# Rebalanced unit assignments and a reordered prologue and first feed-forward step in a hand-synchronised cross-attention plus FFN kernel

A Trainium2 kernel in raw Bass, reviewed for correctness before it was run.

## The reference

~~~python
import numpy as np
import jax
import jax.numpy as jnp
def _softmax(x, axis=-1):
    return jax.nn.softmax(x, axis=axis)
def _gelu(x):
    return jax.nn.gelu(x, approximate=True)
def _silu(x):
    return jax.nn.silu(x)
def _sigmoid(x):
    return jax.nn.sigmoid(x)
def _layernorm(x, axis=-1, eps=1e-05):
    m = jnp.mean(x, axis=axis, keepdims=True)
    v = jnp.var(x, axis=axis, keepdims=True)
    return (x - m) / jnp.sqrt(v + eps)
def _scatter_add(tgt, idx, src, axis=0):
    return tgt.at[idx].add(src)
def _segment_sum(src, seg, n):
    return jax.ops.segment_sum(src, seg, n)
kernel_name = 'mk_xattn_ffn_d1_seqx_r4_76f07a'
def setup_inputs(seed: int=0):
    np.random.seed(seed)
    _w = jnp.asarray
    def _rec_inputs():
        import jax
        import jax.numpy as jnp
        _rk = jax.random.key(seed)
        x = 7.22e-05 + 1 * jax.random.normal(jax.random.fold_in(_rk, 1), (4, 1024, 256), jnp.float32)
        _lenS = 1024 - jax.random.randint(jax.random.fold_in(_rk, 7), (4,), 0, max(1, 1024 // 4) + 1, jnp.int32)
        _lenS2 = 77 - jax.random.randint(jax.random.fold_in(_rk, 8), (4,), 0, max(1, 77 // 4) + 1, jnp.int32)
        _ctx_1024P = jax.random.normal(jax.random.fold_in(_rk, 11), (4, 16, 256), jnp.float32)
        _ctx_1024c = jax.random.dirichlet(jax.random.fold_in(_rk, 511), 0.3 * jnp.ones((16,), jnp.float32), (4, 77))
        _ctx_1024t = jnp.einsum('bsk,bkd->bsd', _ctx_1024c, _ctx_1024P)
        _ctx_1024t = _ctx_1024t * jax.lax.rsqrt(jnp.mean(jnp.square(_ctx_1024t)) + 1e-12) * 0.953939
        ctx_1024 = 4.13588e-05 + 0.999923 * (_ctx_1024t + 0.3 * jax.random.normal(jax.random.fold_in(_rk, 611), (4, 77, 256), jnp.float32))
        return (x, ctx_1024)
    x, ctx_1024 = _rec_inputs()
    def _L0_xattn_setup():
        import jax, jax.numpy as jnp
        import numpy as np
        H = 16
        D_MODEL = 256
        D_K = D_MODEL // H
        key = jax.random.key(seed)
        ks = jax.random.split(key, 11)
        B, S = (4, 512)
        scale_in = 1.0 / np.sqrt(D_MODEL)
        inp = {'q': jax.random.normal(ks[0], (B, S, D_MODEL), jnp.float32), 'k': jax.random.normal(ks[1], (B, S, D_MODEL), jnp.float32), 'v': jax.random.normal(ks[2], (B, S, D_MODEL), jnp.float32), 'Wq': jax.random.normal(ks[3], (D_MODEL, D_MODEL), jnp.float32) * scale_in, 'bq': jnp.zeros((D_MODEL,), jnp.float32), 'Wk': jax.random.normal(ks[4], (D_MODEL, D_K), jnp.float32) * scale_in, 'bk': jnp.zeros((D_K,), jnp.float32), 'Wv': jax.random.normal(ks[5], (D_MODEL, D_K), jnp.float32) * scale_in, 'bv': jnp.zeros((D_K,), jnp.float32), 'Wo': jax.random.normal(ks[6], (D_MODEL, D_MODEL), jnp.float32) * scale_in, 'bo': jnp.zeros((D_MODEL,), jnp.float32)}
        return inp
    _L0_xattn_all = _L0_xattn_setup()
    _L0_xattn_in = {k: v for k, v in _L0_xattn_all.items() if k in ('Wq', 'bq', 'Wk', 'bk', 'Wv', 'bv', 'Wo', 'bo')}
    del _L0_xattn_all
    def _L0_ffn_setup():
        import jax, jax.numpy as jnp
        import numpy as np
        HIDDEN = 256
        INTER = 1024
        key = jax.random.key(seed)
        k1, k2, k3, k4, k5 = jax.random.split(key, 5)
        hidden_states = jax.random.normal(k1, (4, 512, HIDDEN), dtype=jnp.float32)
        W1 = jax.random.normal(k2, (HIDDEN, INTER), dtype=jnp.float32) * (1.0 / np.sqrt(HIDDEN))
        b1 = jax.random.normal(k3, (INTER,), dtype=jnp.float32) * 0.02
        W2 = jax.random.normal(k4, (INTER, HIDDEN), dtype=jnp.float32) * (1.0 / np.sqrt(INTER))
        b2 = jax.random.normal(k5, (HIDDEN,), dtype=jnp.float32) * 0.02
        return {'hidden_states': hidden_states, 'W1': W1, 'b1': b1, 'W2': W2, 'b2': b2}
    _L0_ffn_all = _L0_ffn_setup()
    _L0_ffn_in = {k: v for k, v in _L0_ffn_all.items() if k in ('W1', 'b1', 'W2', 'b2')}
    del _L0_ffn_all
    return {'x': x, 'ctx_1024': ctx_1024, 'L0_xattn_Wq': _L0_xattn_in['Wq'], 'L0_xattn_bq': _L0_xattn_in['bq'], 'L0_xattn_Wk': _L0_xattn_in['Wk'], 'L0_xattn_bk': _L0_xattn_in['bk'], 'L0_xattn_Wv': _L0_xattn_in['Wv'], 'L0_xattn_bv': _L0_xattn_in['bv'], 'L0_xattn_Wo': _L0_xattn_in['Wo'], 'L0_xattn_bo': _L0_xattn_in['bo'], 'L0_ffn_W1': _L0_ffn_in['W1'], 'L0_ffn_b1': _L0_ffn_in['b1'], 'L0_ffn_W2': _L0_ffn_in['W2'], 'L0_ffn_b2': _L0_ffn_in['b2']}
def reference(x, ctx_1024, L0_xattn_Wq, L0_xattn_bq, L0_xattn_Wk, L0_xattn_bk, L0_xattn_Wv, L0_xattn_bv, L0_xattn_Wo, L0_xattn_bo, L0_ffn_W1, L0_ffn_b1, L0_ffn_W2, L0_ffn_b2):
    import jax
    import jax.numpy as jnp
    def _L0_xattn_ref(q, k, v, Wq, bq, Wk, bk, Wv, bv, Wo, bo):
        import jax, jax.numpy as jnp
        import numpy as np
        H = 16
        D_MODEL = 256
        D_K = D_MODEL // H
        B, S, _ = q.shape
        qh = (q @ Wq + bq).reshape(B, S, H, D_K).transpose(0, 2, 1, 3)
        kh = k @ Wk + bk
        vh = v @ Wv + bv
        scores = jnp.einsum('bhqd,bkd->bhqk', qh, kh) / jnp.sqrt(jnp.float32(D_K))
        p = jax.nn.softmax(scores, axis=-1)
        out = jnp.einsum('bhqk,bkd->bhqd', p, vh)
        out = out.transpose(0, 2, 1, 3).reshape(B, S, H * D_K)
        return out @ Wo + bo
    def _L0_ffn_ref(hidden_states, W1, b1, W2, b2):
        import jax, jax.numpy as jnp
        import numpy as np
        HIDDEN = 256
        INTER = 1024
        h = jax.nn.relu(jnp.einsum('bsh,hi->bsi', hidden_states, W1) + b1)
        return jnp.einsum('bsi,ih->bsh', h, W2) + b2
    x = x + _L0_xattn_ref(_layernorm(x, axis=-1), ctx_1024, ctx_1024, L0_xattn_Wq, L0_xattn_bq, L0_xattn_Wk, L0_xattn_bk, L0_xattn_Wv, L0_xattn_bv, L0_xattn_Wo, L0_xattn_bo)
    x = x + _L0_ffn_ref(_layernorm(x, axis=-1), L0_ffn_W1, L0_ffn_b1, L0_ffn_W2, L0_ffn_b2)
    return x
_drawn_inputs = setup_inputs
def setup_inputs(seed=0):
    import zlib
    import numpy as np
    out = dict(_drawn_inputs(seed))
    spreads = {'L0_xattn_bq': (0.0, 0.326),
     'L0_xattn_bk': (0.0, 0.8),
     'L0_xattn_bv': (0.0, 0.1),
     'L0_xattn_bo': (0.0, 0.1)}
    factors = {'L0_ffn_b1': 5.297, 'L0_ffn_b2': 3.77}
    for name, (base, spread) in spreads.items():
        noise = np.random.default_rng([zlib.crc32(name.encode()), seed]).standard_normal(out[name].shape)
        drawn = base * np.exp(spread * noise) if base else spread * noise
        out[name] = jnp.asarray(drawn.astype(out[name].dtype))
    for name, factor in factors.items():
        out[name] = (out[name] * factor).astype(out[name].dtype)
    return out
~~~

## The kernel before

This version passed the check below.

Parts that the change does not touch are left out, as marked.

~~~python
import concourse.bass as bass
from concourse import mybir
from contextlib import ExitStack
F32 = mybir.dt.float32
F32R = mybir.dt.float32r
ALU = mybir.AluOpType
ACT = mybir.ActivationFunctionType
AX = mybir.AxisListType
P = 128
NB, SEQ, D = 4, 1024, 256
KEYS = 77
HEADS, DH = 16, 16
FF = 1024
BLK = 512
NT = BLK // P
NBLK = NB * SEQ // BLK
BLK_PER_B = SEQ // BLK
KC = D // P
FC = FF // P
HH = P // DH
HALVES = HEADS // HH
GH = HH // 2
SROW = HH * KEYS
GROUPS = HEADS // GH
GD = GH * DH
GROW = GH * KEYS
PC = -(-SROW // P)
PW = PC * P
PAIRS = 3
UNITS = HALVES * NT
SCALE = float(DH) ** -0.5
EPS = 1e-5
HI, LO = 0, 1
POOL_UNITS = (1, 3, 5)
POOL_UNITS_0 = tuple(range(7))
STAT_UNITS = (1, 3, 5, 6)
POOL_HIDDEN = (3, 6)
WARM_CTX, WARM_CTXT, WARM_ROWS_0, WARM_SCORES, WARM_ROWS, WARM_ROWS2 = 9, 5, 6, 8, 4, 14
PASSES = ((HI, HI), (LO, HI), (HI, LO))
def xattn_ffn(nc, x, ctx, Wq, bq, Wk, bk, Wv, bv, Wo, bo, W1, b1, W2, b2, out):
    x_blk = x.rearrange("b (c t p) d -> (b c) p t d", t=NT, p=P)
    out_blk = out.rearrange("b (c t p) d -> (b c) p t d", t=NT, p=P)
    stack = ExitStack()
    def sb(name, shape, dt=F32):
        return stack.enter_context(nc.sbuf_tensor(name, shape, dt))
    def sem(name):
        return stack.enter_context(nc.semaphore(name))
    def f(ap):
        return ap.bitcast(F32)
    with stack:
# ... lines 51 to 96 left out
        with ExitStack() as early:
            def tmp(name, shape):
                return early.enter_context(nc.sbuf_tensor(name, shape, F32))
# ... lines 100 to 112 left out
        s_ps = stack.enter_context(nc.psum_tensor("s_ps", [P, 4, 512], F32))
        t_ps = stack.enter_context(nc.psum_tensor("t_ps", [P, 2, 512], F32))
        g_ps = stack.enter_context(nc.psum_tensor("g_ps", [P, 2, 512], F32))
        def subT(ffn, k):
            ps = t_ps if ffn or k % 2 == 0 else g_ps
            return ps[:, :, :].rearrange("p a b -> p (a b)")[:, 0:PW]
        kv_loaded, wk_loaded = sem("kv_loaded"), sem("wk_loaded")
        kv_bias_loaded, bias_loaded, ffn_bias_loaded = sem("kv_bias_loaded"), sem("bias_loaded"), sem("ffn_bias_loaded")
        wq_loaded, wo_loaded = sem("wq_loaded"), sem("wo_loaded")
        w1_loaded, w2_loaded = sem("w1_loaded"), sem("w2_loaded")
        x_loaded, out_stored = sem("x_loaded"), sem("out_stored")
        setup_pool, setup_dve, setup_act, setup_pe = (sem(f"setup_{e}") for e in ("pool", "dve", "act", "pe"))
        wk_repeated, v_rows_made = sem("wk_repeated"), sem("v_rows_made")
        w_hi, w_lo, w_lo_pool = sem("w_hi"), sem("w_lo"), sem("w_lo_pool")
        stats_done = [sem(f"stats{n}_done") for n in (1, 2)]
        aggr_done = [sem(f"aggr{n}_done") for n in (1, 2)]
        nmean_done = [sem(f"nmean{n}_done") for n in (1, 2)]
        lnv_done = [sem(f"lnv{n}_done") for n in (1, 2)]
        rstd_done = [sem(f"rstd{n}_done") for n in (1, 2)]
        refined = [sem(f"refined{n}") for n in (1, 2)]
        xn_done, xn2_done = sem("xn_done"), sem("xn2_done")
        xb_done, x2b_done = sem("xb_done"), sem("x2b_done")
# ... lines 135 to 144 left out
        h_ps, h_hi, hf_done, h_lo = sem("h_ps"), sem("h_hi"), sem("hf_done"), sem("h_lo")
        h_hi_pool = sem("h_hi_pool")
        y_ps, out_done = sem("y_ps"), sem("out_done")
        block = stack.enter_context(nc.Block())
        w1_pieces = [(w1_raw[:, c, h * 512:(h + 1) * 512], w1[:, HI, c, h * 512:(h + 1) * 512],
                      w1[:, LO, c, h * 512:(h + 1) * 512], w1_loaded) for c in range(KC) for h in range(2)]
        w2_pieces = [(w2_raw[:, c:c + 2, :], w2[:, HI, c:c + 2, :], w2[:, LO, c:c + 2, :], w2_loaded)
                     for c in range(0, FC, 2)]
        pieces = w1_pieces + w2_pieces
        assert len(pieces) == UNITS
        def group_part(g):
            a = (g % 2) * 64
            return slice(a, a + 64), slice(64 - a, 128 - a)
        def pool_units(i):
            return POOL_UNITS_0 if isinstance(i, int) and i == 0 else POOL_UNITS
        def prob_low_done(i, k):
            units = pool_units(i)
            before = sum(u < k for u in units)
            more = 0 if isinstance(i, int) and i == 0 else len(POOL_UNITS_0) - len(POOL_UNITS)
            if k in units:
                return p_lo_pool, len(units) * i + before + 1 + more
            return p_lo, (UNITS - len(units)) * i + k - before + 1 - more
        def values_bank(g):
            return 3 - g
        def query_bank(m):
            return 3 - m
        @block.sync
        def _(eng):
            eng.dma_start(x_sb[:, :, :], x_blk[0]).then_inc(x_loaded, 16)
            eng.dma_start(wq_raw[:, :, :], Wq.rearrange("(c p) n -> p c n", p=P)).then_inc(wq_loaded, 16)
            for h in range(HH):
                eng.dma_start(bk_sb[h * DH:(h + 1) * DH, :], bk.rearrange("(d a) -> d a", a=1)).then_inc(kv_bias_loaded, 16)
            eng.dma_start(bv_bc[:, :], bv.partition_broadcast(KEYS)).then_inc(kv_bias_loaded, 16)
            eng.dma_start(bq_sb[:, :], bq.rearrange("(g p) -> p g", p=GD), allow_slow_non_contiguous=True).then_inc(bias_loaded, 16)
            eng.dma_start(bo_bc[:, :], bo.partition_broadcast(P)).then_inc(bias_loaded, 16)
            eng.dma_start(wo_raw[:, :, :], Wo.rearrange("(c p) n -> p c n", p=P)).then_inc(wo_loaded, 16)
            eng.dma_start(w1_raw[:, :, :], W1.rearrange("(c p) n -> p c n", p=P)).then_inc(w1_loaded, 16)
            eng.dma_start(w2_raw[:, :, :], W2.rearrange("(c p) n -> p c n", p=P)).then_inc(w2_loaded, 16)
            eng.dma_start(b1_sb[:, :], b1.rearrange("(m p) -> p m", p=P), allow_slow_non_contiguous=True).then_inc(ffn_bias_loaded, 16)
            eng.dma_start(b2_bc[:, :], b2.partition_broadcast(P)).then_inc(ffn_bias_loaded, 16)
            def load_next(i):
                eng.wait_ge(xb_done, i + 1)
                eng.dma_start(x_sb[:, :, :], x_blk[i + 1]).then_inc(x_loaded, 16)
            def store(i, tp):
                eng.wait_ge(out_done, 2 * i + tp + 1)
                eng.dma_start(out_blk[i][:, 2 * tp:2 * tp + 2, :],
                              x2b[:, 2 * tp:2 * tp + 2, :]).then_inc(out_stored, 16)
# ... lines 192 to 201 left out
            for t in range(NT):
                eng.wait_ge(out_done, 2 * (NBLK - 1) + t + 1)
                eng.dma_start(out_blk[NBLK - 1][:, t, :], x2b[:, t, :]).then_inc(out_stored, 16)
            eng.wait_ge(out_stored, 32 * (NBLK - 1) + 16 * NT)
        @block.tensor
        def _(eng):
# ... lines 208 to 223 left out
            def queries():
                for m in range(KC):
                    mm3(s_ps[:, query_bank(m), :], lambda a, c: wq[:, a, c, m * P:(m + 1) * P],
                        lambda b, c: xnT[:, b, c, :], range(KC)).then_inc(q_ps, 1)
            def scores(u):
                hf, t = divmod(u, NT)
                for j in range(2):
                    for a in (HI, LO):
                        last = nc.tensor.matmul(s_ps[:, 2 * (u % 2) + j, 0:GROW],
                                                qT[:, 2 * hf + j, t * P:(t + 1) * P],
                                                k_cur[:, a, :, :].rearrange("p h k -> p (h k)"),
                                                start=(a == HI), stop=(a == LO))
                last.then_inc(score_ps, 1)
            def ffn_in(i, k):
                def rows(b, c):
                    if k == 0 and b == HI:
# ... lines 240 to 243 left out
            def ffn_out(t, out=None, waits=None):
                def hidden_rows(a, k):
                    if waits is not None and a == HI:
                        eng.wait_ge(h_lo, waits + k + 1)
                    return hT[:, a, k, t * P:(t + 1) * P]
                if out is None:
                    out = g_ps[:, t // 2, (t % 2) * D:(t % 2 + 1) * D]
                mm3(out, hidden_rows,
                    lambda b, k: w2[:, b, k, :], range(FC)).then_inc(y_ps, 1)
            def step(i, ffn, more, ffn_before=True):
                if ffn:
                    if not ffn_before:
                        eng.wait_ge(w_lo_pool, 1 + len(pieces))
                for k in range(UNITS):
                    if ffn:
                        if k == 1 and ffn_before:
                            eng.wait_ge(out_done, 2 * (i - 1))
                        if k >= 2:
                            eng.wait_ge(hf_done, 8 * (i - 1) + k - 1)
                        ffn_in(i - 1, k)
                    eng.wait_ge(sub_done, 8 * i + k + 1)
                    if ffn and k >= 1:
                        eng.wait_ge(e_done, 8 * i + k)
                    if not ffn and k >= 2:
                        eng.wait_ge(e_done, 8 * i + k - 1)
                    if not ffn and k == 1:
                        eng.wait_ge(v_rows_made, 1)
                    for c in range(PC):
                        last = nc.tensor.transpose(subT(ffn, k)[:, c * P:(c + 1) * P],
                                                   s_sub[:, k % 2, c * P:(c + 1) * P], ident[:, :])
                    last.then_inc(subT_ps, 1)
                    if k + 2 < UNITS:
                        scores(k + 2)
                eng.wait_ge(v_ready, i + 1)
                for g in range(4):
                    hf, gg = divmod(g, 2)
                    if gg == 0:
                        for pool in (False, True):
                            units = [u for u in range(NT * (hf + 1)) if (u in pool_units(i)) == pool]
                            if units:
                                eng.wait_ge(*prob_low_done(i, units[-1]))
                    mm3(s_ps[:, values_bank(g), :], lambda a, j: v_cur[:, gg, j, a, :],
# ... lines 286 to 301 left out
                for tp in range(2):
                    for t in (2 * tp, 2 * tp + 1):
                        last = mm3(t_ps[:, tp, (t % 2) * D:(t % 2 + 1) * D],
                                   lambda a, c: attT[:, a, c, t * P:(t + 1) * P],
                                   lambda b, c: wo[:, b, c, :], range(KC))
                    last.then_inc(o_ps, 1)
                if not ffn:
                    first_scores(i + 1)
# ... lines 310 to 330 left out
            eng.wait_ge(setup_pool, 2)
            keep_warm(WARM_CTX)
            eng.wait_ge(kv_loaded, 16)
            for c in range(KC):
                for b in range(NB):
                    last = nc.tensor.transpose(s_ps[:, c, b * KEYS:(b + 1) * KEYS],
                                               ctx_sb[:, b, c * P:(c + 1) * P], ident[0:KEYS, 0:KEYS])
            last.then_inc(setup_pe, 1)
            keep_warm(WARM_CTXT)
            eng.wait_ge(setup_act, 1)
            eng.wait_ge(setup_dve, 1)
            eng.wait_ge(wk_repeated, 1)
            for c in range(KC):
                last = nc.tensor.matmul(s_ps[:, 0, 0:NB * KEYS], wk_rep[:, c, :, :].rearrange("p h d -> p (h d)"),
                                        ctxT[:, c, :], start=(c == 0), stop=(c == KC - 1))
            last.then_inc(setup_pe, 1)
            for b in range(NB):
                for c in range(KC):
                    last = nc.tensor.matmul(s_ps[0:KEYS, 1, b * DH:(b + 1) * DH],
                                            ctxT[:, c, b * KEYS:(b + 1) * KEYS], wv_sb[:, c, :],
                                            start=(c == 0), stop=(c == KC - 1))
            last.then_inc(setup_pe, 1)
            transpose_rows(xn, xn_done, xnT_ps, 0)
            keep_warm(WARM_ROWS_0)
            eng.wait_ge(xnT_lo, 2)
            eng.wait_ge(w_lo, 1)
            queries()
            eng.wait_ge(setup_dve, 5)
            eng.wait_ge(setup_pool, 4)
            for c in range(PC):
                last = nc.tensor.matmul(g_ps[:, c // 4, (c % 4) * P:(c % 4 + 1) * P],
                                        sel[:, c * P:(c + 1) * P],
                                        v_all[:, :, :, :].rearrange("k a b d -> k (a b d)"),
                                        start=True, stop=True)
            last.then_inc(setup_pe, 1)
            first_scores(0)
            keep_warm(WARM_SCORES, t_ps)
# ... lines 368 to 372 left out
            for k in range(FC):
                if k == 1:
                    eng.wait_ge(out_done, 2 * (NBLK - 1))
                if k >= 2:
                    eng.wait_ge(hf_done, 8 * (NBLK - 1) + k - 1)
                ffn_in(NBLK - 1, k)
            for t in range(NT):
                ffn_out(t, s_ps[:, t, 0:D], 8 * (NBLK - 1) if t == 0 else None)
        @block.scalar
        def _(eng):
# ... lines 383 to 385 left out
            eng.preload_act_table_set("natural_log_exp_and_others")
            def inv_std(n, i):
                eng.wait_ge(nmean_done[n], i + 1)
                nc.scalar.activation(lnv[n][:, :], mv[n][:, :, 1], ACT.Ln, bias=eps_sb[:, :]).then_inc(lnv_done[n], 1)
                eng.wait_ge(lnv_done[n], i + 1)
                nc.scalar.activation(rstd[n][:, :], lnv[n][:, :], ACT.Exp, scale=-0.5).then_inc(rstd_done[n], 1)
            def rows_high(dst, ps_done, done, i):
                for c in range(KC):
                    eng.wait_ge(ps_done, 2 * i + c + 1)
                    nc.scalar.activation(dst[:, HI, c, :], t_ps[:, c, :], ACT.Copy).then_inc(done, 1)
            def query_high(i, m):
                eng.wait_ge(q_ps, 2 * i + m + 1)
                for j in range(2):
                    nc.scalar.activation(qT[0:GD, 2 * m + j, :], s_ps[j * GD:(j + 1) * GD, query_bank(m), :], ACT.Identity,
                                         bias=bq_sb[:, 2 * m + j:2 * m + j + 1]).then_inc(q_hi, 1)
            def hidden(i, k, pool_makes=POOL_HIDDEN):
                eng.wait_ge(h_ps, 8 * i + k + 1)
                if k not in pool_makes:
# ... lines 404 to 407 left out
                nc.scalar.activation(h_f[:, k % 2, :], g_ps[:, k % 2, :], ACT.Relu,
                                     bias=b1_sb[:, k:k + 1]).then_inc(hf_done, 1)
            def step(i, ffn, more):
                for k in range(UNITS):
                    hf, t = divmod(k, NT)
                    eng.wait_ge(subT_ps, 8 * i + k + 1)
                    src = subT(ffn, k).rearrange("p (c t) -> p c t", t=P)
                    nc.scalar.activation(pT[:, HI, hf, :, t * P:(t + 1) * P], src, ACT.Exp,
                                         scale=SCALE).then_inc(p_hi, 1)
                    if k >= 2:
                        eng.wait_ge(*prob_low_done(i, k - 2))
                    nc.scalar.activation(e_f[:, k % 2, :], subT(ffn, k), ACT.Exp,
                                         scale=SCALE).then_inc(e_done, 1)
                    if ffn:
                        hidden(i - 1, k)
                    else:
                        raw, high, _, loaded = pieces[k]
                        eng.wait_ge(loaded, 16)
                        nc.scalar.activation(high, raw, ACT.Copy).then_inc(w_hi, 1)
                if more:
                    inv_std(0, i + 1)
                for g in range(4):
                    num, den = group_part(g)
                    hf = g // 2
                    eng.wait_ge(pv_ps, 4 * i + g + 1)
                    nc.scalar.activation(att[num, hf, :], s_ps[den, values_bank(g), :], ACT.Ln).then_inc(log_done, 1)
                    eng.wait_ge(log_done, 4 * i + g + 1)
                    nc.scalar.activation(att[num, hf, :], att[num, hf, :], ACT.Exp, scale=-1.0).then_inc(inv_done, 1)
# ... lines 436 to 439 left out
                att_high(i, 1)
                if more:
                    query_high(i + 1, 0)
                if more and not ffn:
                    query_high(i + 1, 1)
                inv_std(1, i)
                if more and ffn:
                    query_high(i + 1, 1)
                rows_high(x2nT, x2nT_ps, x2nT_hi, i)
            def att_high(i, hf):
                eng.wait_ge(att_done, 4 * i + 2 * hf + 2)
                nc.scalar.activation(attT[:, HI, hf, :], att[:, hf, :], ACT.Copy).then_inc(att_hi, 1)
            eng.wait_ge(setup_pe, 1)
            nc.scalar.activation(ctxT[:, :, :], s_ps[:, 0:KC, 0:NB * KEYS], ACT.Copy).then_inc(setup_act, 1)
            eng.wait_ge(setup_dve, 1)
            inv_std(0, 0)
            eng.wait_ge(kv_bias_loaded, 16 * (HH + 1))
            eng.wait_ge(setup_pe, 2)
            nc.scalar.activation(k_rep[:, HI, :].bitcast(F32R), s_ps[:, 0, 0:NB * KEYS], ACT.Identity,
                                 bias=bk_sb[:, :]).then_inc(setup_act, 1)
            eng.wait_ge(wq_loaded, 16)
            nc.scalar.activation(wq[:, HI, :, :], wq_raw[:, :, :], ACT.Copy).then_inc(w_hi, 1)
            rows_high(xnT, xnT_ps, xnT_hi, 0)
            eng.wait_ge(wo_loaded, 16)
            nc.scalar.activation(wo[:, HI, :, :], wo_raw[:, :, :], ACT.Copy).then_inc(w_hi, 1)
            eng.wait_ge(bias_loaded, 32)
            query_high(0, 0)
            query_high(0, 1)
            eng.wait_ge(setup_pe, 4)
            nc.scalar.activation(v_rows[:, 0:4, :, :, :].rearrange("p c a b d -> p (c a b d)"),
                                 g_ps[:, 0, :], ACT.Copy)
            nc.scalar.activation(v_rows[:, 4, :, :, :].rearrange("p a b d -> p (a b d)"),
                                 g_ps[:, 1, 0:P], ACT.Copy).then_inc(v_rows_made, 1)
            step(0, False, True)
            eng.wait_ge(ffn_bias_loaded, 32)
            step(1, True, True)
            with eng.Fori(2, NBLK - 1) as i:
                step(i, True, True)
            step(NBLK - 1, True, False)
            for k in range(FC):
                hidden(NBLK - 1, k, ())
        @block.vector
        def _(eng):
            def stats(n, src, i, tiles):
                for t in tiles:
                    nc.vector.bn_stats(st[n][:, t, :], src[:, t, :]).then_inc(stats_done[n], 1)
            def moments(n, i):
                for t in range(NT):
                    nc.vector.bn_aggr(mv[n][:, t, :], st[n][:, t, :]).then_inc(aggr_done[n], 1)
                eng.wait_ge(aggr_done[n], 4 * (i + 1))
                nc.vector.tensor_scalar(nmean[n][:, :], mv[n][:, :, 0], -1.0, None, ALU.mult).then_inc(nmean_done[n], 1)
            def normed(n, dst, src, done, i):
                eng.wait_ge(rstd_done[n], i + 1)
                nc.vector.tensor_tensor(y2[n][:, :], rstd[n][:, :], rstd[n][:, :], ALU.mult).then_inc(refined[n], 1)
                eng.wait_ge(refined[n], 4 * i + 1)
                nc.vector.scalar_tensor_tensor(vy2[n][:, :], mv[n][:, :, 1], EPS, y2[n][:, :],
                                               ALU.add, ALU.mult).then_inc(refined[n], 1)
                eng.wait_ge(refined[n], 4 * i + 2)
                nc.vector.tensor_scalar(corr[n][:, :], vy2[n][:, :], -0.5, 1.5, ALU.mult, ALU.add).then_inc(refined[n], 1)
                eng.wait_ge(refined[n], 4 * i + 3)
                nc.vector.tensor_tensor(istd[n][:, :], rstd[n][:, :], corr[n][:, :], ALU.mult).then_inc(refined[n], 1)
                eng.wait_ge(refined[n], 4 * i + 4)
                for t in range(NT):
                    nc.vector.tensor_scalar(dst[:, t, :], src[:, t, :], nmean[n][:, t:t + 1],
                                            istd[n][:, t:t + 1], ALU.add, ALU.mult).then_inc(done, 1)
            def rows_low(dst, high_done, done, i):
                for c in range(KC):
                    eng.wait_ge(high_done, 2 * i + c + 1)
                    nc.vector.tensor_tensor(dst[:, LO, c, :], t_ps[:, c, :], f(dst[:, HI, c, :]),
                                            ALU.subtract).then_inc(done, 1)
            def query_low(i, m):
                for j in range(2):
                    g = 2 * m + j
                    eng.wait_ge(q_hi, GROUPS * i + g + 1)
                    nc.vector.scalar_tensor_tensor(qT[GD:P, g, :], s_ps[j * GD:(j + 1) * GD, query_bank(m), :],
                                                   bq_sb[:, g:g + 1], f(qT[0:GD, g, :]),
                                                   ALU.add, ALU.subtract).then_inc(q_lo, 1)
            def prob_low(i, k):
                if k in pool_units(i):
                    return
                hf, t = divmod(k, NT)
                eng.wait_ge(e_done, 8 * i + k + 1)
                nc.vector.tensor_tensor(pT[:, LO, hf, :, t * P:(t + 1) * P],
                                        e_f[:, k % 2, :].rearrange("p (c t) -> p c t", t=P),
                                        f(pT[:, HI, hf, :, t * P:(t + 1) * P]), ALU.subtract).then_inc(p_lo, 1)
            def att_low(i, hf):
                eng.wait_ge(att_hi, 2 * i + hf + 1)
                nc.vector.tensor_tensor(attT[:, LO, hf, :], att[:, hf, :], f(attT[:, HI, hf, :]),
                                        ALU.subtract).then_inc(att_lo, 1)
            def result(i, tp):
                eng.wait_ge(y_ps, 4 * i + 2 * tp + 2)
                nc.vector.tensor_tensor(x2b[:, 2 * tp:2 * tp + 2, :],
                                        g_ps[:, tp, :].rearrange("p (t d) -> p t d", d=D),
                                        x2b[:, 2 * tp:2 * tp + 2, :], ALU.add).then_inc(out_done, 1)
            def step(i, ffn, more):
                for k in range(UNITS):
                    eng.wait_ge(score_ps, 8 * i + k + 1)
                    s = s_ps[:, 2 * (k % 2):2 * (k % 2) + 2, 0:GROW].rearrange("p j (h k) -> p j h k", k=KEYS)
                    m = smax[:, k % 2, :].rearrange("p (j h) -> p j h", j=2)
                    nc.vector.tensor_reduce(m, s, AX.X, ALU.max).then_inc(max_done, 1)
                    if more and k == 7:
                        eng.wait_ge(stats_done[0], 4 * (i + 2))
                    if k >= 2:
                        prob_low(i, k - 2)
                        eng.wait_ge(subT_ps, 8 * i + k - 1)
                    eng.wait_ge(max_done, 8 * i + k + 1)
                    nc.vector.tensor_tensor(s_sub[:, k % 2, 0:SROW].rearrange("p (j h k) -> p j h k", j=2, k=KEYS),
                                            s, m.unsqueeze(3).broadcast_to([P, 2, GH, KEYS]),
                                            ALU.subtract).then_inc(sub_done, 1)
                    if more and k in STAT_UNITS:
                        if k == STAT_UNITS[0]:
                            eng.wait_ge(x_loaded, 16 * (i + 2))
                        stats(0, x_sb, i + 1, [STAT_UNITS.index(k)])
                    if more and k == 7:
                        moments(0, i + 1)
                prob_low(i, UNITS - 2)
                prob_low(i, UNITS - 1)
                if more:
# ... lines 558 to 561 left out
                    nc.vector.tensor_tensor(att[num, g // 2, :], s_ps[num, values_bank(g), :], att[num, g // 2, :],
                                            ALU.mult).then_inc(att_done, 1)
                    if g == 2:
                        att_low(i, 0)
                        if more:
                            rows_low(xnT, xnT_hi, xnT_lo, i + 1)
                att_low(i, 1)
                if not ffn:
                    query_low(i + 1, 0)
                    query_low(i + 1, 1)
                if ffn:
                    eng.wait_ge(x2b_done, i)
                if more and ffn:
                    result(i - 1, 0)
                for tp in range(2):
                    eng.wait_ge(o_ps, 2 * i + tp + 1)
                    nc.vector.tensor_tensor(x2[:, 2 * tp:2 * tp + 2, :],
                                            t_ps[:, tp, :].rearrange("p (t d) -> p t d", d=D),
                                            xb[:, 2 * tp:2 * tp + 2, :], ALU.add).then_inc(x2_done, 1)
                    eng.wait_ge(x2_done, 2 * i + tp + 1)
                    stats(1, x2, i, (2 * tp, 2 * tp + 1))
                eng.wait_ge(stats_done[1], 4 * (i + 1))
                nc.vector.tensor_scalar(count2[:, :], st[1][:, :, 0], 2.0, None, ALU.mult)
                moments(1, i)
                if more and ffn:
                    query_low(i + 1, 0)
                normed(1, xn2, x2, xn2_done, i)
                if more and ffn:
                    query_low(i + 1, 1)
                if ffn and not more:
                    result(i - 1, 0)
                rows_low(x2nT, x2nT_hi, x2nT_lo, i)
                if ffn:
                    result(i - 1, 1)
            nc.vector.memset(eps_sb[:, :], EPS)
            nc.vector.memset(s_sub[:, :, SROW:PW], 0.0).then_inc(setup_dve, 1)
            eng.wait_ge(x_loaded, 16)
            stats(0, x_sb, 0, range(NT))
            eng.wait_ge(stats_done[0], 4)
            moments(0, 0)
            normed(0, xn, x_sb, xn_done, 0)
            eng.wait_ge(w_hi, 1)
            nc.vector.tensor_tensor(wq[:, LO, :, :], wq_raw[:, :, :], f(wq[:, HI, :, :]),
                                    ALU.subtract).then_inc(w_lo, 1)
            rows_low(xnT, xnT_hi, xnT_lo, 0)
            eng.wait_ge(setup_act, 2)
            nc.vector.scalar_tensor_tensor(k_rep[:, LO, :].bitcast(F32R), s_ps[:, 0, 0:NB * KEYS], bk_sb[:, :],
                                           k_rep[:, HI, :], ALU.add, ALU.subtract).then_inc(setup_dve, 1)
            eng.wait_ge(kv_bias_loaded, 16 * (HH + 1))
            eng.wait_ge(setup_pe, 3)
            nc.vector.tensor_tensor(v_f[:, :, :], s_ps[0:KEYS, 1, 0:NB * DH].rearrange("k (b d) -> k b d", d=DH),
                                    bv_bc[:, :].unsqueeze(1).broadcast_to([KEYS, NB, DH]), ALU.add).then_inc(setup_dve, 1)
            eng.wait_ge(setup_dve, 3)
            nc.vector.tensor_copy(v_all[:, HI, :, :].bitcast(F32R), v_f[:, :, :]).then_inc(setup_dve, 1)
            eng.wait_ge(setup_dve, 4)
            nc.vector.tensor_tensor(v_all[:, LO, :, :].bitcast(F32R), v_f[:, :, :], v_all[:, HI, :, :],
                                    ALU.subtract).then_inc(setup_dve, 1)
            eng.wait_ge(bias_loaded, 32)
            query_low(0, 0)
            query_low(0, 1)
            step(0, False, True)
            step(1, True, True)
            with eng.Fori(2, NBLK - 1) as i:
                step(i, True, True)
            step(NBLK - 1, True, False)
            for k in range(FC):
                eng.wait_ge(hf_done, 8 * (NBLK - 1) + k + 1)
                nc.vector.tensor_tensor(hT[:, LO, k, :], h_f[:, k % 2, :], f(hT[:, HI, k, :]),
                                        ALU.subtract).then_inc(h_lo, 1)
            eng.wait_ge(x2b_done, NBLK)
            for t in range(NT):
                eng.wait_ge(y_ps, 4 * (NBLK - 1) + t + 1)
                nc.vector.tensor_tensor(x2b[:, t, :], s_ps[:, t, 0:D], x2b[:, t, :],
                                        ALU.add).then_inc(out_done, 1)
        @block.gpsimd
        def _(eng):
# ... lines 638 to 640 left out
            def keys(i):
                b = i // BLK_PER_B
                for a in (HI, LO):
                    last = nc.gpsimd.tensor_tensor(
                        k_cur[:, a, :, :], k_rep[:, a, bass.ds(b * KEYS, KEYS)].unsqueeze(1).broadcast_to([P, GH, KEYS]),
                        k_mask[:, :].unsqueeze(2).broadcast_to([P, GH, KEYS]), ALU.mult)
                last.then_inc(k_ready, 1)
            def values(i):
                b = i // BLK_PER_B
                for gg in range(2):
                    num, _ = group_part(gg)
                    for a in (HI, LO):
                        last = nc.gpsimd.tensor_tensor(
                            v_cur[:, gg, :, a, num].rearrange("p j (h d) -> p j h d", d=DH),
                            v_rows[:, 2 * gg:2 * gg + PAIRS, a, bass.ds(b, 1), :].broadcast_to([P, PAIRS, GH, DH]),
                            v_mask[:, gg, :, :].unsqueeze(3).broadcast_to([P, PAIRS, GH, DH]), ALU.mult)
                last.then_inc(v_ready, 1)
            def hidden_low(i, k):
                eng.wait_ge(hf_done, 8 * i + k + 1)
                if k in POOL_HIDDEN:
                    nc.gpsimd.tensor_tensor(hT[:, HI, k, :], h_f[:, k % 2, :], zero_sb[:, :].broadcast_to([P, BLK]),
                                            ALU.add).then_inc(h_hi_pool, 1)
                    eng.wait_ge(h_hi_pool, len(POOL_HIDDEN) * i + POOL_HIDDEN.index(k) + 1)
                nc.gpsimd.tensor_tensor(hT[:, LO, k, :], h_f[:, k % 2, :], f(hT[:, HI, k, :]),
                                        ALU.subtract).then_inc(h_lo, 1)
            def prob_low(i, k):
                hf, t = divmod(k, NT)
                eng.wait_ge(e_done, 8 * i + k + 1)
                nc.gpsimd.tensor_tensor(pT[:, LO, hf, :, t * P:(t + 1) * P],
                                        e_f[:, k % 2, :].rearrange("p (c t) -> p c t", t=P),
# ... lines 671 to 678 left out
            def step(i, ffn, more, stored):
# ... lines 680 to 688 left out
                if more:
# ... lines 690 to 696 left out
                    eng.wait_ge(x2_done, 2 * (i + 1))
                    eng.wait_ge(xn_done, 4 * (i + 2))
                    plus_row(xb, x_sb, bo_bc).then_inc(xb_done, 1)
            nc.gpsimd.memset(zero_sb[:, :], 0.0)
            nc.gpsimd.memset(ident[:, :], 0.0).then_inc(setup_pool, 1)
            eng.wait_ge(setup_pool, 1)
            nc.gpsimd.affine_select(out=ident[:, :], in_=ident[:, :], compare_op=ALU.not_equal, fill=1.0,
# ... lines 704 to 706 left out
            nc.gpsimd.tensor_copy(sel[:, 0:SROW].rearrange("k (h j) -> k h j", j=KEYS),
                                  ident[0:KEYS, 0:KEYS].unsqueeze(1).broadcast_to([KEYS, HH, KEYS])).then_inc(setup_pool, 1)
            eng.wait_ge(wk_loaded, 32)
            nc.gpsimd.tensor_copy(wk_rep[:, :, :, :],
                                  wk_raw[:, :, :].unsqueeze(2).broadcast_to([P, KC, HH, DH])).then_inc(wk_repeated, 1)
            nc.gpsimd.memset(p_mask[:, :], 1.0)
            nc.gpsimd.memset(v_mask[:, :, :, :], 1.0).then_inc(setup_pool, 1)
# ... lines 714 to 725 left out
            eng.wait_ge(setup_pool, 8)
            nc.gpsimd.tensor_tensor(k_mask[:, :], p_mask[:, 0:GH], p_mask[:, GH:HH], ALU.add).then_inc(setup_pool, 1)
            for gg in range(2):
                _, den = group_part(gg)
                for a in (HI, LO):
                    dst = v_cur[:, gg, :, a, den].rearrange("p j (h d) -> p j h d", d=DH)
                    mask = v_mask[:, gg, :, :].unsqueeze(3).broadcast_to([P, PAIRS, GH, DH])
                    nc.gpsimd.tensor_scalar(dst, mask, 1.0 if a == HI else 0.0, 0.0, ALU.mult, ALU.add)
            eng.wait_ge(setup_pool, 9)
            eng.wait_ge(setup_dve, 2)
            keys(0)
            eng.wait_ge(bias_loaded, 32)
            eng.wait_ge(x_loaded, 16)
            plus_row(xb, x_sb, bo_bc).then_inc(xb_done, 1)
            eng.wait_ge(w_hi, 2)
            nc.gpsimd.tensor_tensor(wo[:, LO, :, :], wo_raw[:, :, :], f(wo[:, HI, :, :]),
                                    ALU.subtract).then_inc(w_lo_pool, 1)
            eng.wait_ge(v_rows_made, 1)
            values(0)
            step(0, False, True, False)
            eng.wait_ge(ffn_bias_loaded, 32)
            step(1, True, True, False)
            with eng.Fori(2, NBLK - 1) as i:
                step(i, True, True, True)
            step(NBLK - 1, True, False, True)
            eng.wait_ge(out_stored, 32 * (NBLK - 1))
            x2_plus_bias(NBLK - 1)
_INS = ["x", "ctx_1024", "L0_xattn_Wq", "L0_xattn_bq", "L0_xattn_Wk", "L0_xattn_bk", "L0_xattn_Wv",
        "L0_xattn_bv", "L0_xattn_Wo", "L0_xattn_bo", "L0_ffn_W1", "L0_ffn_b1", "L0_ffn_W2", "L0_ffn_b2"]
def kernel(**inputs):
# ... lines 756 to 761 left out
    for name in _INS:
        a = _np.ascontiguousarray(inputs[name])
        arrays[f"in_{name}_dram"] = a
        args.append(nc.dram_tensor(f"in_{name}_dram", a.shape, _mybir.dt.from_np(a.dtype), kind="ExternalInput").ap())
    out = nc.dram_tensor("out_dram", (NB, SEQ, D), F32, kind="ExternalOutput").ap()
# ... lines 767 to 770 left out
~~~

## The change

The change shortens the start of the kernel and evens out the load on the engines. The first `x` block arrives in two halves, the transposes of `xn` run ahead of the key and value projections, and half of the FFN weight rounding moves in front of step 0. The Vector engine takes the first score unit of step 1 inside the tail of step 0, and the Tensor engine runs that unit's transposes before its first hidden-layer matmuls. The tables that divide low-part and hidden units between engines, and the table of statistics units, are shifted to suit.

~~~diff
--- before.py
+++ after.py
@@ -30,13 +30,13 @@
 UNITS = HALVES * NT
 SCALE = float(DH) ** -0.5
 EPS = 1e-5
 HI, LO = 0, 1
-POOL_UNITS = (1, 3, 5)
+POOL_UNITS = (0, 3, 6)
 POOL_UNITS_0 = tuple(range(7))
-STAT_UNITS = (1, 3, 5, 6)
-POOL_HIDDEN = (3, 6)
-WARM_CTX, WARM_CTXT, WARM_ROWS_0, WARM_SCORES, WARM_ROWS, WARM_ROWS2 = 9, 5, 6, 8, 4, 14
+STAT_UNITS = (1, 2, 4, 5)
+POOL_HIDDEN = (2, 5)
+WARM_CTX, WARM_CTXT, WARM_ROWS_0, WARM_SCORES, WARM_ROWS, WARM_ROWS2 = 9, 2, 1, 8, 4, 14
 PASSES = ((HI, HI), (LO, HI), (HI, LO))
 def xattn_ffn(nc, x, ctx, Wq, bq, Wk, bk, Wv, bv, Wo, bo, W1, b1, W2, b2, out):
     x_blk = x.rearrange("b (c t p) d -> (b c) p t d", t=NT, p=P)
     out_blk = out.rearrange("b (c t p) d -> (b c) p t d", t=NT, p=P)
@@ -121,8 +121,9 @@
         wq_loaded, wo_loaded = sem("wq_loaded"), sem("wo_loaded")
         w1_loaded, w2_loaded = sem("w1_loaded"), sem("w2_loaded")
         x_loaded, out_stored = sem("x_loaded"), sem("out_stored")
         setup_pool, setup_dve, setup_act, setup_pe = (sem(f"setup_{e}") for e in ("pool", "dve", "act", "pe"))
+        x_half_loaded = sem("x_half_loaded")
         wk_repeated, v_rows_made = sem("wk_repeated"), sem("v_rows_made")
         w_hi, w_lo, w_lo_pool = sem("w_hi"), sem("w_lo"), sem("w_lo_pool")
         stats_done = [sem(f"stats{n}_done") for n in (1, 2)]
         aggr_done = [sem(f"aggr{n}_done") for n in (1, 2)]
@@ -150,9 +151,9 @@
                       w1[:, LO, c, h * 512:(h + 1) * 512], w1_loaded) for c in range(KC) for h in range(2)]
         w2_pieces = [(w2_raw[:, c:c + 2, :], w2[:, HI, c:c + 2, :], w2[:, LO, c:c + 2, :], w2_loaded)
                      for c in range(0, FC, 2)]
         pieces = w1_pieces + w2_pieces
-        assert len(pieces) == UNITS
+        EARLY_PIECES = len(pieces) - UNITS // 2
         def group_part(g):
             a = (g % 2) * 64
             return slice(a, a + 64), slice(64 - a, 128 - a)
         def pool_units(i):
@@ -169,9 +170,10 @@
         def query_bank(m):
             return 3 - m
         @block.sync
         def _(eng):
-            eng.dma_start(x_sb[:, :, :], x_blk[0]).then_inc(x_loaded, 16)
+            eng.dma_start(x_sb[:, 0:2, :], x_blk[0][:, 0:2, :]).then_inc(x_half_loaded, 16)
+            eng.dma_start(x_sb[:, 2:4, :], x_blk[0][:, 2:4, :]).then_inc(x_loaded, 16)
             eng.dma_start(wq_raw[:, :, :], Wq.rearrange("(c p) n -> p c n", p=P)).then_inc(wq_loaded, 16)
             for h in range(HH):
                 eng.dma_start(bk_sb[h * DH:(h + 1) * DH, :], bk.rearrange("(d a) -> d a", a=1)).then_inc(kv_bias_loaded, 16)
             eng.dma_start(bv_bc[:, :], bv.partition_broadcast(KEYS)).then_inc(kv_bias_loaded, 16)
@@ -249,32 +251,39 @@
                 if out is None:
                     out = g_ps[:, t // 2, (t % 2) * D:(t % 2 + 1) * D]
                 mm3(out, hidden_rows,
                     lambda b, k: w2[:, b, k, :], range(FC)).then_inc(y_ps, 1)
+            def hidden(i, k, ffn_before):
+                if k == 1 and ffn_before:
+                    eng.wait_ge(out_done, 2 * (i - 1))
+                if k >= 2:
+                    eng.wait_ge(hf_done, 8 * (i - 1) + k - 1)
+                ffn_in(i - 1, k)
+            def unit(i, k, ffn):
+                eng.wait_ge(sub_done, 8 * i + k + 1)
+                if ffn and k >= 1:
+                    eng.wait_ge(e_done, 8 * i + k)
+                if not ffn and k >= 2:
+                    eng.wait_ge(e_done, 8 * i + k - 1)
+                if not ffn and k == 1:
+                    eng.wait_ge(v_rows_made, 1)
+                for c in range(PC):
+                    last = nc.tensor.transpose(subT(ffn, k)[:, c * P:(c + 1) * P],
+                                               s_sub[:, k % 2, c * P:(c + 1) * P], ident[:, :])
+                last.then_inc(subT_ps, 1)
+                if k + 2 < UNITS:
+                    scores(k + 2)
             def step(i, ffn, more, ffn_before=True):
                 if ffn:
                     if not ffn_before:
                         eng.wait_ge(w_lo_pool, 1 + len(pieces))
                 for k in range(UNITS):
-                    if ffn:
-                        if k == 1 and ffn_before:
-                            eng.wait_ge(out_done, 2 * (i - 1))
-                        if k >= 2:
-                            eng.wait_ge(hf_done, 8 * (i - 1) + k - 1)
-                        ffn_in(i - 1, k)
-                    eng.wait_ge(sub_done, 8 * i + k + 1)
-                    if ffn and k >= 1:
-                        eng.wait_ge(e_done, 8 * i + k)
-                    if not ffn and k >= 2:
-                        eng.wait_ge(e_done, 8 * i + k - 1)
-                    if not ffn and k == 1:
-                        eng.wait_ge(v_rows_made, 1)
-                    for c in range(PC):
-                        last = nc.tensor.transpose(subT(ffn, k)[:, c * P:(c + 1) * P],
-                                                   s_sub[:, k % 2, c * P:(c + 1) * P], ident[:, :])
-                    last.then_inc(subT_ps, 1)
-                    if k + 2 < UNITS:
-                        scores(k + 2)
+                    led = k == 0 and ffn and not ffn_before
+                    if ffn and not led:
+                        hidden(i, k, ffn_before)
+                    unit(i, k, ffn)
+                    if led:
+                        hidden(i, k, ffn_before)
                 eng.wait_ge(v_ready, i + 1)
                 for g in range(4):
                     hf, gg = divmod(g, 2)
                     if gg == 0:
@@ -336,8 +345,9 @@
                     last = nc.tensor.transpose(s_ps[:, c, b * KEYS:(b + 1) * KEYS],
                                                ctx_sb[:, b, c * P:(c + 1) * P], ident[0:KEYS, 0:KEYS])
             last.then_inc(setup_pe, 1)
             keep_warm(WARM_CTXT)
+            transpose_rows(xn, xn_done, xnT_ps, 0)
             eng.wait_ge(setup_act, 1)
             eng.wait_ge(setup_dve, 1)
             eng.wait_ge(wk_repeated, 1)
             for c in range(KC):
@@ -349,9 +359,8 @@
                     last = nc.tensor.matmul(s_ps[0:KEYS, 1, b * DH:(b + 1) * DH],
                                             ctxT[:, c, b * KEYS:(b + 1) * KEYS], wv_sb[:, c, :],
                                             start=(c == 0), stop=(c == KC - 1))
             last.then_inc(setup_pe, 1)
-            transpose_rows(xn, xn_done, xnT_ps, 0)
             keep_warm(WARM_ROWS_0)
             eng.wait_ge(xnT_lo, 2)
             eng.wait_ge(w_lo, 1)
             queries()
@@ -419,12 +428,10 @@
                     nc.scalar.activation(e_f[:, k % 2, :], subT(ffn, k), ACT.Exp,
                                          scale=SCALE).then_inc(e_done, 1)
                     if ffn:
                         hidden(i - 1, k)
-                    else:
-                        raw, high, _, loaded = pieces[k]
-                        eng.wait_ge(loaded, 16)
-                        nc.scalar.activation(high, raw, ACT.Copy).then_inc(w_hi, 1)
+                    elif k % 2 == 1:
+                        weight_high(EARLY_PIECES + k // 2)
                 if more:
                     inv_std(0, i + 1)
                 for g in range(4):
                     num, den = group_part(g)
@@ -445,22 +452,26 @@
                 inv_std(1, i)
                 if more and ffn:
                     query_high(i + 1, 1)
                 rows_high(x2nT, x2nT_ps, x2nT_hi, i)
+            def weight_high(k):
+                raw, high, _, loaded = pieces[k]
+                eng.wait_ge(loaded, 16)
+                nc.scalar.activation(high, raw, ACT.Copy).then_inc(w_hi, 1)
             def att_high(i, hf):
                 eng.wait_ge(att_done, 4 * i + 2 * hf + 2)
                 nc.scalar.activation(attT[:, HI, hf, :], att[:, hf, :], ACT.Copy).then_inc(att_hi, 1)
+            eng.wait_ge(setup_dve, 1)
+            inv_std(0, 0)
             eng.wait_ge(setup_pe, 1)
             nc.scalar.activation(ctxT[:, :, :], s_ps[:, 0:KC, 0:NB * KEYS], ACT.Copy).then_inc(setup_act, 1)
-            eng.wait_ge(setup_dve, 1)
-            inv_std(0, 0)
+            eng.wait_ge(wq_loaded, 16)
+            nc.scalar.activation(wq[:, HI, :, :], wq_raw[:, :, :], ACT.Copy).then_inc(w_hi, 1)
+            rows_high(xnT, xnT_ps, xnT_hi, 0)
             eng.wait_ge(kv_bias_loaded, 16 * (HH + 1))
             eng.wait_ge(setup_pe, 2)
             nc.scalar.activation(k_rep[:, HI, :].bitcast(F32R), s_ps[:, 0, 0:NB * KEYS], ACT.Identity,
                                  bias=bk_sb[:, :]).then_inc(setup_act, 1)
-            eng.wait_ge(wq_loaded, 16)
-            nc.scalar.activation(wq[:, HI, :, :], wq_raw[:, :, :], ACT.Copy).then_inc(w_hi, 1)
-            rows_high(xnT, xnT_ps, xnT_hi, 0)
             eng.wait_ge(wo_loaded, 16)
             nc.scalar.activation(wo[:, HI, :, :], wo_raw[:, :, :], ACT.Copy).then_inc(w_hi, 1)
             eng.wait_ge(bias_loaded, 32)
             query_high(0, 0)
@@ -469,8 +480,10 @@
             nc.scalar.activation(v_rows[:, 0:4, :, :, :].rearrange("p c a b d -> p (c a b d)"),
                                  g_ps[:, 0, :], ACT.Copy)
             nc.scalar.activation(v_rows[:, 4, :, :, :].rearrange("p a b d -> p (a b d)"),
                                  g_ps[:, 1, 0:P], ACT.Copy).then_inc(v_rows_made, 1)
+            for k in range(EARLY_PIECES):
+                weight_high(k)
             step(0, False, True)
             eng.wait_ge(ffn_bias_loaded, 32)
             step(1, True, True)
             with eng.Fori(2, NBLK - 1) as i:
@@ -530,23 +543,31 @@
                 eng.wait_ge(y_ps, 4 * i + 2 * tp + 2)
                 nc.vector.tensor_tensor(x2b[:, 2 * tp:2 * tp + 2, :],
                                         g_ps[:, tp, :].rearrange("p (t d) -> p t d", d=D),
                                         x2b[:, 2 * tp:2 * tp + 2, :], ALU.add).then_inc(out_done, 1)
-            def step(i, ffn, more):
+            def scores_of(k):
+                return s_ps[:, 2 * (k % 2):2 * (k % 2) + 2, 0:GROW].rearrange("p j (h k) -> p j h k", k=KEYS)
+            def max_of(k):
+                return smax[:, k % 2, :].rearrange("p (j h) -> p j h", j=2)
+            def maximum(i, k):
+                eng.wait_ge(score_ps, 8 * i + k + 1)
+                nc.vector.tensor_reduce(max_of(k), scores_of(k), AX.X, ALU.max).then_inc(max_done, 1)
+            def minus_maximum(i, k):
+                eng.wait_ge(max_done, 8 * i + k + 1)
+                nc.vector.tensor_tensor(s_sub[:, k % 2, 0:SROW].rearrange("p (j h k) -> p j h k", j=2, k=KEYS),
+                                        scores_of(k), max_of(k).unsqueeze(3).broadcast_to([P, 2, GH, KEYS]),
+                                        ALU.subtract).then_inc(sub_done, 1)
+            def step(i, ffn, more, led):
                 for k in range(UNITS):
-                    eng.wait_ge(score_ps, 8 * i + k + 1)
-                    s = s_ps[:, 2 * (k % 2):2 * (k % 2) + 2, 0:GROW].rearrange("p j (h k) -> p j h k", k=KEYS)
-                    m = smax[:, k % 2, :].rearrange("p (j h) -> p j h", j=2)
-                    nc.vector.tensor_reduce(m, s, AX.X, ALU.max).then_inc(max_done, 1)
+                    if not (led and k == 0):
+                        maximum(i, k)
                     if more and k == 7:
                         eng.wait_ge(stats_done[0], 4 * (i + 2))
                     if k >= 2:
                         prob_low(i, k - 2)
                         eng.wait_ge(subT_ps, 8 * i + k - 1)
-                    eng.wait_ge(max_done, 8 * i + k + 1)
-                    nc.vector.tensor_tensor(s_sub[:, k % 2, 0:SROW].rearrange("p (j h k) -> p j h k", j=2, k=KEYS),
-                                            s, m.unsqueeze(3).broadcast_to([P, 2, GH, KEYS]),
-                                            ALU.subtract).then_inc(sub_done, 1)
+                    if not (led and k == 0):
+                        minus_maximum(i, k)
                     if more and k in STAT_UNITS:
                         if k == STAT_UNITS[0]:
                             eng.wait_ge(x_loaded, 16 * (i + 2))
                         stats(0, x_sb, i + 1, [STAT_UNITS.index(k)])
@@ -567,9 +588,8 @@
                             rows_low(xnT, xnT_hi, xnT_lo, i + 1)
                 att_low(i, 1)
                 if not ffn:
                     query_low(i + 1, 0)
-                    query_low(i + 1, 1)
                 if ffn:
                     eng.wait_ge(x2b_done, i)
                 if more and ffn:
                     result(i - 1, 0)
@@ -582,11 +602,15 @@
                     stats(1, x2, i, (2 * tp, 2 * tp + 1))
                 eng.wait_ge(stats_done[1], 4 * (i + 1))
                 nc.vector.tensor_scalar(count2[:, :], st[1][:, :, 0], 2.0, None, ALU.mult)
                 moments(1, i)
-                if more and ffn:
-                    query_low(i + 1, 0)
+                if more:
+                    query_low(i + 1, 0 if ffn else 1)
+                if not ffn:
+                    maximum(i + 1, 0)
                 normed(1, xn2, x2, xn2_done, i)
+                if not ffn:
+                    minus_maximum(i + 1, 0)
                 if more and ffn:
                     query_low(i + 1, 1)
                 if ffn and not more:
                     result(i - 1, 0)
@@ -594,10 +618,12 @@
                 if ffn:
                     result(i - 1, 1)
             nc.vector.memset(eps_sb[:, :], EPS)
             nc.vector.memset(s_sub[:, :, SROW:PW], 0.0).then_inc(setup_dve, 1)
+            eng.wait_ge(x_half_loaded, 16)
+            stats(0, x_sb, 0, (0, 1))
             eng.wait_ge(x_loaded, 16)
-            stats(0, x_sb, 0, range(NT))
+            stats(0, x_sb, 0, (2, 3))
             eng.wait_ge(stats_done[0], 4)
             moments(0, 0)
             normed(0, xn, x_sb, xn_done, 0)
             eng.wait_ge(w_hi, 1)
@@ -618,13 +644,13 @@
                                     ALU.subtract).then_inc(setup_dve, 1)
             eng.wait_ge(bias_loaded, 32)
             query_low(0, 0)
             query_low(0, 1)
-            step(0, False, True)
-            step(1, True, True)
+            step(0, False, True, False)
+            step(1, True, True, True)
             with eng.Fori(2, NBLK - 1) as i:
-                step(i, True, True)
-            step(NBLK - 1, True, False)
+                step(i, True, True, False)
+            step(NBLK - 1, True, False, False)
             for k in range(FC):
                 eng.wait_ge(hf_done, 8 * (NBLK - 1) + k + 1)
                 nc.vector.tensor_tensor(hT[:, LO, k, :], h_f[:, k % 2, :], f(hT[:, HI, k, :]),
                                         ALU.subtract).then_inc(h_lo, 1)
@@ -734,8 +760,9 @@
             eng.wait_ge(setup_pool, 9)
             eng.wait_ge(setup_dve, 2)
             keys(0)
             eng.wait_ge(bias_loaded, 32)
+            eng.wait_ge(x_half_loaded, 16)
             eng.wait_ge(x_loaded, 16)
             plus_row(xb, x_sb, bo_bc).then_inc(xb_done, 1)
             eng.wait_ge(w_hi, 2)
             nc.gpsimd.tensor_tensor(wo[:, LO, :, :], wo_raw[:, :, :], f(wo[:, HI, :, :]),
~~~

## The check

The check is the build for the chip, then a run in the instruction-level simulator with its race detector on. The run must end, and the outputs must be finite and agree with the reference within bounds. The ways it can end:

A. it passes
B. a data race: two accesses to the same memory (SBUF, PSUM or DRAM) that nothing orders, a PSUM bank conflict among them
C. a semaphore race: a wait that different increments can meet, or an increment or clear that is not ordered with a wait and can change what the wait sees
D. deadlock or hang: instructions wait on each other for ever, whether the build finds the cycle, the simulator stops, or the run times out
E. NaN or inf turns up in an output or on the way
F. wrong values: finite, but they differ from the reference by more than the check allows
G. a read of memory that was never written or still holds another tile's data, or an access out of bounds
H. the build refuses the kernel: no space, an operand or instruction that the hardware rules do not allow, or a check of the builder such as low-precision accumulation
I. the chip stops the program with an error

## The review, before the run

**Highest risk: `t_ps` between step 0 and step 1.** `subT(ffn, k)` returns `t_ps` for every `k` when `ffn` is true. With `SROW` = 616, `PC` = 5 and `PW` = 640, a unit's transposes fill all of bank 0 and 128 columns of bank 1. The tail of step 0 uses the same two banks for the transposed `xn2`. The Scalar engine reads them in `rows_high(x2nT, x2nT_ps, x2nT_hi, i)`, and the Vector engine reads them in `rows_low(x2nT, x2nT_hi, x2nT_lo, i)`.

In the old step 1, `ffn_in(0, 0)` came before the transposes of unit 0. Its `rows` helper has a guard at `if k == 0 and b == HI:`. The guarded line is not shown, but the helper must wait there for the finished `x2nT` rows. That wait also ensured that both readers had finished with `t_ps`.

The new order has `led = k == 0 and ffn and not ffn_before`, so `unit(1, 0, True)` runs first. Its waits are:
- `w_lo_pool` at 9, which covers Pool weight parts and says nothing about `x2nT`.
- `sub_done` at 8·1+0+1 = 9.
- No `e_done` wait, because that needs `k >= 1`.

The ninth `sub_done` now comes from `minus_maximum(i + 1, 0)` in step 0. On the Vector queue it stands after `normed(1, ...)` and before `rows_low(x2nT, ...)`. It can therefore fire while the Scalar engine is still copying `t_ps` and before the Vector engine has read it.

The Tensor engine's own order only places the new transposes after its `xn2` transposes. In the visible code, nothing orders them after either reader. The windows are also close in time: a subtraction over 616 columns runs beside eight transposes and two 512-column copies. The PSUM page of the Trainium skill says a Tensor write and another engine's access to the same bank and quadrant collide without arbitration. Even without a collision, the low part would be taken from score data. This place deserves the least trust. A wait for `x2nT_lo` in the omitted tail of `step` would save it, but the old order had no need of one there.

**Split `x` load.** `x_half_loaded` is separate, and `x_loaded` still reaches 16 for block 0, so `16 * (i + 2)` holds later. Vector and Pool wait for both. Safe.

**Prologue order.** Scalar does `inv_std`, `ctxT`, `wq`, `rows_high`, then `k_rep`. Tensor does the `ctx` transposes, the `xn` transposes, then waits `setup_act` 1. Vector's `normed` needs only `inv_std`. There is no cycle. Key projections reuse `s_ps` bank 0 after `ctxT` is copied.

**Weight pieces.** `EARLY_PIECES` = 8 − 4 = 4. Pieces 0–3 come early and 4–7 at units 1, 3, 5, 7. The order of `w_hi` is unchanged.

**Low-part counts.** With `(0, 3, 6)`, step 0 gives 7 Pool increments and 1 Vector increment. In step 1, unit 0 expects `p_lo_pool` 3+0+1+4 = 8, and unit 1 expects `p_lo` 5+1−1+1−4 = 2. Both agree. The last units before the value matmuls come from the same table. `POOL_HIDDEN` keeps two entries, so `h_hi_pool` keeps its stride.

**Statistics.** `STAT_UNITS` still has four entries, all before the `k == 7` wait.

**Early maximum.** `query_low(1, 1)` precedes `maximum(1, 0)`, so `first_scores(1)` can get its query rows. `max_done` and `sub_done` each give their ninth increment once, since step 1 skips unit 0. `s_sub[:, 0]` was last read by unit 6 of step 0, before the value matmuls that Vector depends on. `scores(2)` overwrites banks 0 and 1 only after `sub_done` 9. Safe.

**Numerics and build.** No dtype, shape or new operand form is introduced.

Chances: A 9%, B 83%, C 1%, D 3%, E 0.5%, F 2%, G 0.5%, H 0.5%, I 0.5%.

Forecast: B

## The result

The version failed with a data race.

~~~text
PsumBankConflict: PSUM bank conflict (core 0): Activation READ(t_ps) and the earlier PE WRITE(t_ps) both use PSUM bank 4, partitions 0-31, and nothing orders them: the earlier instruction is PE instruction #253 and engine Activation is only synchronized with PE instructions through #248. Two engines may not access one 2048-byte PSUM bank within the same 32-partition quadrant at the same time, reads included and whether or not their bytes overlap (here partitions 0-127 on PE and 0-127 on Activation): the bank is one single-ported RAM per partition and the hardware does not arbitrate. On trn2 the NEFF runs to completion and NRT reports TRAINIUM_NC_ERROR_TYPE_PSUM_COLLISION (NRT_EXEC_COMPLETED_WITH_ERR, code 1004), a colliding read can return corrupted data and a colliding Activation or DVE write is mostly dropped; measured for every pairing of a PE write, an Activation read or write and a DVE read or write in one block, clean across quadrants and across banks. Order the two with a semaphore wait, or put them on different banks. (neuron-cc's scheduler fences such pairs, in a pass concourse does not run; Tile serializes the accesses to each PSUM bank.)
Prior Instruction I-439 :  PE Matmult out=[dt.float32@t_ps_set+384:[[1024, 128], [1, 128]]] in=[dt.float32@ident_set:[[128, 128], [1, 128]], dt.float32@s_sub_set+384:[[1280, 128], [1, 128]]] start_tensor_calc=True stop_tensor_calc=True is_transpose=True tile_size=(128, 128) tile_position=(0, 0) 
Current Instruction I-1824 : ACT Activation wait:S[x2nT_ps]>=1 out=[dt.float32r@x2nT_set:[[2048, 128], [1, 512]]] in=[dt.float32@t_ps_set:[[1024, 128], [1, 512]], 0, 1, 0] func=ActivationFunctionType.Copy  update:S[x2nT_hi]++1
~~~

## The repair

A later version passed the same check. Against the failing version:

~~~diff
--- before.py
+++ after.py
@@ -271,24 +271,21 @@
                                                s_sub[:, k % 2, c * P:(c + 1) * P], ident[:, :])
                 last.then_inc(subT_ps, 1)
                 if k + 2 < UNITS:
                     scores(k + 2)
             def step(i, ffn, more, ffn_before=True):
                 if ffn:
                     if not ffn_before:
                         eng.wait_ge(w_lo_pool, 1 + len(pieces))
                 for k in range(UNITS):
-                    led = k == 0 and ffn and not ffn_before
-                    if ffn and not led:
+                    if ffn:
                         hidden(i, k, ffn_before)
                     unit(i, k, ffn)
-                    if led:
-                        hidden(i, k, ffn_before)
                 eng.wait_ge(v_ready, i + 1)
                 for g in range(4):
                     hf, gg = divmod(g, 2)
                     if gg == 0:
                         for pool in (False, True):
                             units = [u for u in range(NT * (hf + 1)) if (u in pool_units(i)) == pool]
                             if units:
                                 eng.wait_ge(*prob_low_done(i, units[-1]))
                     mm3(s_ps[:, values_bank(g), :], lambda a, j: v_cur[:, gg, j, a, :],
~~~

## Why

**Fault.** In step 1 the Tensor engine rewrites `t_ps` with score transposes before the transposed `xn2` rows of step 0 have been copied out of it. The message names this pair, and the waits in the code allow it.

**The reader.** The Activation instruction waits for `x2nT_ps` to reach 1. In `rows_high` the threshold is `2 * i + c + 1`, so this is `i = 0`, `c = 0`: the first `x2nT` copy in step 0. It reads 512 columns of `t_ps` bank 0, which is PSUM bank 4 because `s_ps` takes the first four banks.

**The writer.** The PE instruction transposes `s_sub_set+384` into `t_ps_set+384`.
- Offset 384 is `c = 3` in slot 0 of `s_sub`, so the unit is even.
- It is not from step 0, because the Scalar engine had already waited for `subT_ps` on every unit there.
- It is not unit 2 or later of step 1. For `k >= 1` an FFN unit of step 1 waits for `e_done` at 8 + `k`, a count above 8 that the Scalar engine reaches only after its step 0 copies.
- Unit 0 of step 1 remains.

**How the order was lost.** Two edits combine.
1. On the Tensor engine, `led = k == 0 and ffn and not ffn_before` puts `unit(i, k, ffn)` before `hidden(i, k, ffn_before)`. The visible waits in front of the transposes are then `w_lo_pool` and `sub_done` at 8·1+0+1 = 9. Neither refers to the `x2nT` copies.
2. On the Vector engine, `minus_maximum(i + 1, 0)` now stands in the tail of step 0, before `rows_low(x2nT, x2nT_hi, x2nT_lo, i)`. It gives the ninth `sub_done`. Before, that increment came at the start of step 1, after `rows_low`, which itself waits for `x2nT_hi`.

By the code, the old Vector order alone would have kept the transposes behind both readers. For the old Tensor order, whose guard is not printed, the evidence is that the repair below passed. With both gone, nothing visible does.

**The tool's numbers.** Activation was synchronised through PE #248, and the conflicting write is #253. This fits one more `xn2` transpose at #249 and unit 0's chunks 0 to 3 at #250 to #253. That numbering is an inference, since the body of `transpose_rows` is not printed. In the tool's order the write is the earlier of the two, so the copy was about to read score data.

**The repair.** It removes `led`, so `hidden(i, k, ffn_before)` again runs before `unit(i, k, ffn)` for every FFN unit. `ffn_in(0, 0)` consumes the `x2nT` rows made from `t_ps`. Its helper has the guard `if k == 0 and b == HI:`, whose body is not printed. With the Tensor queue in program order, unit 0's transposes fall behind whatever `ffn_in` waits for. This restores a real data dependence, so it is a cure and not a silenced check. Every changed line of the repair belongs to it.

The repair keeps the early maximum on Vector, the split `x` load, the new prologue order, `EARLY_PIECES` and all the unit tables. That version passed, so with the old Tensor order none of them fails this check.

**Not settled.** The run stopped at the Scalar pair. The like conflict with Vector's `rows_low`, which also reads `t_ps`, follows from the code but was not reported. Two other cures follow from the code and are not run: keep `led` and wait for `x2nT_lo` to reach 2 before the transposes, or move `minus_maximum(i + 1, 0)` behind `rows_low`.

## On a chip

Yes, it can go wrong there, depending on timing. The PSUM page of the Trainium skill says the hardware does not arbitrate a Tensor write and a Scalar read of one bank and quadrant at the same time: the run ends with a collision error, and the read can return wrong data. By the code there is also harm without an exact overlap if the transposes come first, because they then replace the `xn2` rows before they are copied and the FFN would work on score data.

## The review in hindsight

The review was right. The step that decided it was to list what now stands in front of `unit(1, 0, True)`, find only `w_lo_pool` and `sub_done` 9, and then trace that ninth increment to `minus_maximum(i + 1, 0)`, ahead of `rows_low` on the Vector queue. That joined the two edits, which look harmless when read one engine at a time. It also allowed for a wait in the unprinted tail of `step` and gave a reason to doubt one.

The review described the overlap as transposes running while the Scalar engine copies. The run puts the conflicting write before the first `x2nT` copy. That is a matter of degree and does not change the cause or the letter.

## What to carry to other kernels

When work on one engine is moved ahead of other work, list the waits it used to stand behind and ask which buffer each of them also protected. Here a wait for a matmul's input was also one of the two orderings that kept a PSUM bank from being rewritten too early. Check moves on two engines together: an increment moved earlier on one queue and a consumer moved earlier on another can remove both orderings that covered the same bank. For each PSUM bank that is reused, name the semaphore by which the next writer learns that every reader has finished.
